# A change to a kernel

A Trainium2 kernel in raw Bass. Each change is traced through the code before it is run; then its result is given, and at the end why.

## The inputs

From the reference program:

~~~python
kernel_name = 'mk_gnn_preln_d4_gnn_r16_955f91'
~~~

The reference program's inputs, by name, type and shape:

~~~text
x: float32 [6250, 128]
src: int32 [200000]
dst: int32 [200000]
edge_attr_64: float32 [200000, 64]
edge_weight: float32 [200000]
edge_weight1: float32 [200000, 1]
node_vec1: float32 [6250, 1]
L0_gnn_W1: float32 [128, 128]
L0_gnn_b1: float32 [128]
L0_gnn_W2: float32 [128, 128]
L0_gnn_b2: float32 [128]
L1_gnn_Wq: float32 [128, 128]
L1_gnn_bq: float32 [128]
L1_gnn_Wk: float32 [128, 128]
L1_gnn_bk: float32 [128]
L1_gnn_Wv: float32 [128, 128]
L1_gnn_bv: float32 [128]
L1_gnn_We: float32 [64, 8]
L1_gnn_be: float32 [8]
L1_gnn_Wc1: float32 [1, 32]
L1_gnn_bc1: float32 [32]
L1_gnn_Wc2: float32 [32, 8]
L1_gnn_bc2: float32 [8]
L1_gnn_Wd1: float32 [1, 16]
L1_gnn_bd1: float32 [16]
L1_gnn_Wd2: float32 [16, 8]
L1_gnn_bd2: float32 [8]
L1_gnn_Wo: float32 [128, 128]
L1_gnn_bo: float32 [128]
L1_gnn_gamma: float32 [128]
L1_gnn_beta: float32 [128]
L2_gnn_w_self: float32 [128, 128]
L2_gnn_b_self: float32 [128]
L2_gnn_w_neigh: float32 [128, 128]
L2_gnn_b_neigh: float32 [128]
L3_gnn_W: float32 [128, 128]
L3_gnn_b: float32 [128]
~~~

## The kernel

This version passes the check below. Parts that the changes do not touch are left out, as marked.

~~~python
from contextlib import ExitStack
import concourse.bass as bass
from concourse import mybir
F32, F32R = mybir.dt.float32, mybir.dt.float32r
F16 = mybir.dt.float16
BF16 = mybir.dt.bfloat16
I16, I32 = mybir.dt.int16, mybir.dt.int32
ALU = mybir.AluOpType
ACT = mybir.ActivationFunctionType
AX = mybir.AxisListType
P = 128
N, E, D = 6250, 200000, 128
# ... lines 13 to 19 left out
WPB = P // WN
# ... lines 21 to 75 left out
HALF = P // 2
# ... lines 77 to 83 left out
    def __call__(self, ins, by=1):
# ... lines 85 to 98 left out
        self.columns, self.groups = -(-self.windows // P), -(-visits // P)
# ... lines 100 to 106 left out
def index_loads(nc, c, src, dst, edge_weight, sb):
# ... lines 108 to 111 left out
    x.pad, x.before = c.x[:, CG:CG + 2, :].bitcast(I32), c.x[0:1, CG + 3, 0:1].bitcast(I32)
    x.s_tables = c.early_sem("ix_tables")
    nf, rest, half = (E // P) // P, E // P % P, E % P
# ... lines 115 to 128 left out
    x.tails_here = c.L.dma(sp.dma_start(x.tail_row[rest:rest + 1, nf, 0:half], dst[whole * P:E].rearrange("(p e) -> p e", e=half)))
# ... lines 130 to 151 left out
    S.dma(pool.dma_start(c.ends_d[whole:whole + 1, 0:2 * P].rearrange("a (k e) -> a k e", k=2)[:, :, half:P], x.pad[0:1, :, half:P]))
    for k, a in enumerate((dst, src)):
        S.dma(pool.dma_start(c.ends_d[whole:whole + 1, k * P:k * P + half], a[whole * P:E].rearrange("(r e) -> r e", e=half)))
# ... lines 155 to 157 left out
    for d, a, k in ((c.dst_d, dst, 0), (c.weight_d, edge_weight, 1)):
        pad = x.pad[:, k, :] if k == 0 else x.pad[:, k, :].bitcast(F32)
        S.dma(pool.dma_start(d[whole + 1:CROWS, :], pad[0:left, :]))
        S.dma(pool.dma_start(d[whole:whole + 1, half:P], pad[0:1, half:P]))
        x.padded = S.dma(pool.dma_start(d[whole:whole + 1, 0:half], a[whole * P:E].rearrange("(r e) -> r e", e=half)))
    return x
def index_tables(nc, c, x, edges):
# ... lines 165 to 172 left out
    with ExitStack() as ctx:
# ... lines 174 to 305 left out
        def read(dest, i0, n, b, t, shift, scale=None):
            wait(ve, t)
            m = min(n * P, dest.shape[1] - i0 * P)
            if scale is None:
                freed[b] = V(ve.tensor_scalar(dest[:, i0 * P:i0 * P + m], ps[:, b, 0:m], shift, None, ALU.add))
            else:
                freed[b] = V(ve.tensor_scalar(dest[:, i0 * P:i0 * P + m], ps[:, b, 0:m], scale, shift, ALU.mult, ALU.add))
        short_tables(((by_rows.firstv_i, c.firstv_d), (by_rows.reg, c.regv_d), (by_rows.place, c.placev_d), (by_nodes.firstv_i, c.first_d), (by_nodes.reg, c.reg_d), (keys.reg, c.kreg_d)))
        edges.batches(0, 4)
        before = []
# ... lines 316 to 426 left out
        self.cti, self.reg, self.headi = sb("k_cti", [P, V2G], I32), sb("k_reg", [P, V2G], I32), sb("k_headi", [P, 1], I32)
        self.row, self.ci, self.cf = sb("k_row", [P, V2G]), sb("k_ci", [P, V2G], I32), sb("k_cf", [P, V2G])
        self.head, self.prev = sb("k_head", [P, 1]), sb("k_prev", [P, V2G])
        self.low, self.high, self.tid = sb("k_low", [P, V2G], I32), sb("k_high", [P, V2G], I32), sb("k_tid", [P, V2G])
        self.rel, self.junk = room[:, 0:V2G, :], sb("k_junk", [P, NB])
        self.ends = c.kw[:].rearrange("p k n -> p (k n)").bitcast(I32)[:, 0:V2G * (2 * P + 1)].rearrange("p (i e) -> p i e", e=2 * P + 1)
        self.sel = c.kw[:].rearrange("p k n -> p (k n)").bitcast(F32)[:, V2G * (2 * P + 1):V2G * (2 * P + 1) + P // UK * P].rearrange("p (l e) -> p l e", e=P)
        self.seg, self.pen = (c.x[:, k * CG:(k + 1) * CG, :] for k in range(2))
        self.flag = c.x[:, 2 * CG:3 * CG, :].bitcast(BF16).rearrange("p i (k e) -> p k i e", k=2)
        halves = room2[:].rearrange("p i e -> p (i e)")[:, 0:V2G * P].rearrange("p (k n) -> p k n", k=2)
        self.relh, self.penh = (halves[:, k, :].bitcast(dt).rearrange("p (i e) -> p i e", e=P) for k, dt in enumerate((F16, BF16)))
    def chain(self, *ins):
        for i in ins:
            m = self.c.V(i)
        wait(self.nc.vector, m)
        return m
    def places(self):
        nc, c, chain = self.nc, self.c, self.chain
        ve, tid_i = nc.vector, self.tid_i
        chain(ve.tensor_scalar(self.low[:], tid_i[:, 0:V2G], EB - 1, None, ALU.bitwise_and), ve.tensor_scalar(self.high[:], tid_i[:, 0:V2G], 4, None, ALU.arith_shift_right))
        chain(ve.scalar_tensor_tensor(out=self.tid[:], in0=self.low[:], scalar=float(VT), in1=self.high[:], op0=ALU.mult, op1=ALU.add),
              ve.tensor_tensor(self.fv[:], self.firsts, c.iota[:, 0:NB], ALU.add))
        for i in range(V2G):
            chain(ve.tensor_scalar(self.junk[:, 0:NB - 1], self.fv[:, 1:NB], self.tid[:, i:i + 1], None, ALU.is_le, ALU.add, accum_out=self.wt[:, i:i + 1]))
        chain(ve.tensor_tensor(self.ct[:], self.tid[:], self.wt[:], ALU.subtract), ve.tensor_scalar(self.w128[:], self.wt[:], float(P), None, ALU.mult))
        chain(ve.tensor_scalar(self.ct[:], self.ct[:], 0.0, NCH - 1.0, ALU.max, ALU.min))
        self.placed = chain(ve.tensor_copy(self.cti[:], self.ct[:]))
        chain(ve.tensor_scalar(self.reg[:], self.wt[:], 3.0 * KW, None, ALU.mult), ve.tensor_scalar(self.ci[:], self.cti[:], EG - 1, None, ALU.bitwise_and), ve.tensor_scalar(self.headi[:], tid_i[:, 0:1], HEADS - 1, None, ALU.bitwise_and),
              ve.tensor_copy(self.sel[:].rearrange("p l (v h) -> p l v h", h=HEADS), c.ident[:, :].rearrange("p (l v) -> p l v", v=UK).unsqueeze(3).to_broadcast([P, P // UK, UK, HEADS])))
        chain(ve.tensor_scalar(self.cf[:], self.ci[:], 1.0 - HEADS, None, ALU.mult), ve.tensor_scalar(self.head[:], self.headi[:], float(EG), None, ALU.mult))
        self.ready = chain(ve.scalar_tensor_tensor(out=self.row[:], in0=self.ct[:], scalar=float(HEADS), in1=self.cf[:], op0=ALU.mult, op1=ALU.add))
    def gather(self):
        pool = self.nc.gpsimd
        wait(pool, self.placed)
        for i in range(V2G):
            self.got = self.c.Q.dma(pool.indirect_dma_start(out=self.ends[:, i, :], out_offset=None, in_=self.c.ends_d[:, :], in_offset=bass.IndirectOffsetOnAxis(ap=self.cti[:, i:i + 1], axis=0)))
    def sources(self):
        ve = self.nc.vector
        wait(ve, self.got)
        return self.chain(ve.tensor_copy(self.rel, self.ends[:, :, P:2 * P]))
    def rows(self, ps):
        nc, c = self.nc, self.c
        ve, pe, V, T = nc.vector, nc.tensor, c.V, c.T
        rows_of = ps[:, 0:P // UK * V2G].rearrange("p (l i) -> p l i", i=V2G)
        wait(pe, (V.sem, V.n))
        for k in range(P // UK):
            t = T(pe.matmul(rows_of[:, k, :], self.sel[:, k, :], self.row[:], start=True, stop=True))
        wait(ve, t)
        whole = NG2 * UK // P * (P // UK)
        V(ve.tensor_scalar(c.index[:, 0:whole, UK].rearrange("p (i l) -> p l i", l=P // UK), rows_of[:, :, 0:V2G - 1], self.head[:, 0:1], None, ALU.add))
        wait(pe, self.chain(ve.tensor_scalar(c.index[:, whole:NG2, UK], rows_of[:, 0:NG2 - whole, V2G - 1], self.head[:, 0:1], None, ALU.add)))
    def masks(self):
        nc, c, chain = self.nc, self.c, self.chain
        ve, pool, S = nc.vector, nc.gpsimd, c.S
        ends, rel, relh, penh, seg, pen, flag, prev = self.ends, self.rel, self.relh, self.penh, self.seg, self.pen, self.flag, self.prev
        chain(ve.tensor_tensor(prev[:], ends[:, :, 2 * P], ends[:, :, 0], ALU.is_equal),
              ve.tensor_tensor(rel, ends[:, :, 0:P], self.w128[:, :].unsqueeze(2).to_broadcast([P, V2G, P]), ALU.subtract))
        chain(ve.tensor_scalar(relh, rel, -1.0, float(P), ALU.max, ALU.min), ve.tensor_scalar(seg, rel, 0.0, P - 1.0, ALU.max, ALU.min))
        chain(ve.tensor_tensor(pen, seg, rel, ALU.is_equal), ve.tensor_tensor(flag[:, 0, :, 1:P], seg[:, :, 1:P], seg[:, :, 0:P - 1], ALU.is_equal),
              ve.scalar_tensor_tensor(out=flag[:, 0, :, 0], in0=ends[:, :, 0], scalar=0.0, in1=prev[:], op0=ALU.is_ge, op1=ALU.mult))
        chain(ve.tensor_tensor(flag[:, 0, :, 1:P], flag[:, 0, :, 1:P], pen[:, :, 1:P], ALU.mult))
        m = chain(ve.tensor_scalar(penh, pen, -1.0, -NEG, ALU.add, ALU.mult), ve.tensor_scalar(flag[:, 1, :, :], flag[:, 0, :, :], -1.0, -NEG, ALU.add, ALU.mult))
        wait(pool, m)
        full = NV2 // P
        for d, t in ((c.rel_d, relh), (c.flag_d[0], flag[:, 0, :, :]), (c.flag_d[1], flag[:, 1, :, :]), (c.pen_d, penh)):
            S.dma(pool.dma_start(d[0:full * P, :].rearrange("(i p) e -> p i e", p=P), t[:, 0:full, :]))
            S.dma(pool.dma_start(d[full * P:NV2, :], t[0:NV2 - full * P, full, :]))
        return (S.sem, S.n)
class EdgeTerms:
    def __init__(self, nc, c, a, ctx):
        self.nc, self.c, self.a = nc, c, a
        def sb(name, shape, dt=F32):
            return ctx.enter_context(nc.sbuf_tensor("et_" + name, shape, dt))
        def psum(name, n=1):
            return ctx.enter_context(nc.psum_tensor("et_" + name, [P, n * 512], F32))
        self.attr, self.attrT = sb("attr", [P, ER, EGROUPS, EG * EF]), sb("attrT", [P, 2, EPAIRS, EG * P])
        self.dist, self.hid = sb("dist", [32 + 8, ER, 2, P]), sb("hid", [P, 2, 2, 2 * P])
        self.out_e, self.out_d = sb("out_e", [P, 2, EG * P]), sb("out_d", [P, 2, 2, P])
        self.we, self.wd, self.pick = sb("we", [P, 2, 32]), sb("wd", [P, 2, HEADS, EG]), sb("pick", [32 + 8, P])
        self.we2, self.wd2, self.wd1 = sb("we2", [P, HEADS]), sb("wd2", [P, HEADS]), sb("wd1", [32 + 8, HD])
        self.b8, self.bi, self.mk = sb("b8", [P, 1]), sb("bi", [P, 1], I32), sb("mk", [P, 2 * EG])
        self.be, self.bd2, self.bd1 = (sb(n, [P, 1]) for n in ("be", "bd2", "bd1"))
        self.ps_t = [psum(f"t{k}") for k in range(2)]
        self.ps_e, self.ps_h = psum("e", 2), psum("h", 2)
        self.s_wide, self.s_w, self.s_mk, self.s_z, self.s_wz, self.s_tr, self.s_trr, self.s_emm, self.s_dmm, self.s_hid, self.s_pick, self.s_re, self.s_rd, self.s_go = (c.early_sem("et_" + n) for n in ("wide", "w", "mk", "z", "wz", "tr", "trr", "emm", "dmm", "hid", "pick", "re", "rd", "go"))
        self.s_ste, self.s_std = ([c.early_sem(f"et_st{n}{k}") for k in range(2)] for n in "ed")
        self.s_attr, self.s_dist = ([c.early_sem(f"et_{n}{k}") for k in range(ER)] for n in ("attr", "dist"))
    def weights(self):
        nc, c, a, sp, pool, ve = self.nc, self.c, self.a, self.nc.sync, self.nc.gpsimd, self.nc.vector
        wide = {n: nc.dram_tensor("et_wide_" + n, shape, F32, kind="Internal").ap() for n, shape in (("be", (P // HEADS, HEADS)), ("bd2", (P // (HEADS * EG), HEADS, EG)), ("bd1", (P // HD, HD)))}
        wide2 = nc.dram_tensor("et_wide_wd2", (P // HD, HD * HEADS), F32, kind="Internal").ap()
        for n in ("be", "bd1"):
            sp.dma_start(wide[n], a["L1_gnn_" + n].rearrange("(a n) -> a n", a=1).to_broadcast(list(wide[n].shape))).then_inc(self.s_wide, 16)
        with nc.allow_non_contiguous_dma(reason="a short vector"):
            for k in range(EG):
                sp.dma_start(wide["bd2"][:, :, k:k + 1], a["L1_gnn_bd2"].rearrange("(g n a) -> g n a", g=1, a=1).to_broadcast([P // (HEADS * EG), HEADS, 1])).then_inc(self.s_wide, 16)
        sp.dma_start(wide2, a["L1_gnn_Wd2"].rearrange("k h -> (k h)").rearrange("(a n) -> a n", a=1).to_broadcast([P // HD, HD * HEADS])).then_inc(self.s_wide, 16)
        for k in range(2):
            sp.dma_start(self.we2[k * EF:(k + 1) * EF, :], a["L1_gnn_We"]).then_inc(self.s_w, 16)
            sp.dma_start(self.wd1[32 * k:32 * k + 8, :], a["L1_gnn_Wd1"].to_broadcast([8, HD])).then_inc(self.s_w, 16)
        self.load(0, 0)
        sp.wait_ge(self.s_wide, 16 * 7)
        with nc.allow_non_contiguous_dma(reason="short vectors"):
            sp.dma_start(self.be[:], wide["be"].rearrange("c (n a) -> (c n) a", a=1)).then_inc(self.s_w, 16)
            sp.dma_start(self.bd1[:], wide["bd1"].rearrange("c (n a) -> (c n) a", a=1)).then_inc(self.s_w, 16)
            sp.dma_start(self.bd2[:], wide["bd2"].rearrange("g h (n a) -> (g h n) a", a=1)).then_inc(self.s_w, 16)
            sp.dma_start(self.wd2[:], wide2.rearrange("c (k h) -> (c k) h", h=HEADS)).then_inc(self.s_w, 16)
        for k in range(1, ER):
            self.load(k, k)
        pool.memset(self.we[:], 0.0).then_inc(self.s_z, 1)
        pool.iota(self.bi[:], [[0, 1]], channel_multiplier=1).then_inc(self.s_z, 1)
        ve.wait_ge(self.s_z, 2)
        ve.tensor_scalar(self.bi[:], self.bi[:], 4, None, ALU.arith_shift_right).then_inc(self.s_mk, 1)
        ve.wait_ge(self.s_mk, 1)
        ve.tensor_copy(self.b8[:], self.bi[:]).then_inc(self.s_mk, 1)
        ve.wait_ge(self.s_mk, 2)
        ve.tensor_scalar(self.mk[:], c.iota[:, 0:2 * EG], self.b8[:, 0:1], None, ALU.is_equal).then_inc(self.s_mk, 1)
        pool.wait_ge(self.s_mk, 3)
        pool.wait_ge(self.s_w, 16 * 8)
        made = 0
        for k in range(2):
            rows, low = slice(k * EF, (k + 1) * EF), slice(32 * k, 32 * k + 8)
            for g in range(2):
                pool.tensor_copy(self.we[rows, g, g * HEADS:(g + 1) * HEADS], self.we2[rows, :]).then_inc(self.s_wz, 1)
                made += 1
                pool.wait_ge(self.s_wz, made)
            pool.tensor_tensor(self.wd[:, k, :, :], self.mk[:, k * EG:(k + 1) * EG].unsqueeze(1).to_broadcast([P, HEADS, EG]), self.wd2[:, :].unsqueeze(2).to_broadcast([P, HEADS, EG]), ALU.mult).then_inc(self.s_wz, 1)
            pool.wait_ge(self.s_wz, made + 1)
            pool.tensor_tensor(self.pick[low, :].rearrange("b (c k) -> b c k", k=HD), c.ident[low, low].unsqueeze(2).to_broadcast([8, 8, HD]), self.wd1[low, :].unsqueeze(1).to_broadcast([8, 8, HD]), ALU.mult).then_inc(self.s_wz, 1)
            made += 2
            pool.wait_ge(self.s_wz, made)
    def load(self, i, slot):
        sp, a = self.nc.sync, self.a
        sp.dma_start(self.attr[:, slot, :, :], a["edge_attr_64"][bass.DynSlice(i * EC * P, EC * P), :].rearrange("(g p r) k -> p g (r k)", p=P, r=EG)).then_inc(self.s_attr[slot], 16)
        dist = a["edge_weight1"][bass.DynSlice(i * EC * P, EC * P), :].rearrange("(s g c e) a -> g c s (e a)", s=2, g=2, e=P)
        for g in range(2):
            sp.dma_start(self.dist[32 * g:32 * g + 8, slot, :, :], dist[g]).then_inc(self.s_dist[slot], 16)
    def load_last(self, slot):
        sp, a = self.nc.sync, self.a
        first = (EBATCH - 1) * EC * P
        groups = (E - first) // (EG * P)
        rest = E - first - groups * EG * P
        sp.dma_start(self.attr[:, slot, 0:groups, :], a["edge_attr_64"][first:first + groups * EG * P, :].rearrange("(g p r) k -> p g (r k)", p=P, r=EG)).then_inc(self.s_attr[slot], 16)
        sp.dma_start(self.attr[0:rest // EG, slot, groups, :], a["edge_attr_64"][E - rest:E, :].rearrange("(p r) k -> p (r k)", r=EG)).then_inc(self.s_attr[slot], 16)
        ew = a["edge_weight1"].rearrange("e a -> (e a)")
        for chunk in range(0, EC, 8):
            lo = first + chunk * P
            n = min(8, (E - lo) // P)
            low = chunk // 8 % 2 * 32
            sp.dma_start(self.dist[low:low + n, slot, chunk // 16, :], ew[lo:lo + n * P].rearrange("(c e) -> c e", e=P)).then_inc(self.s_dist[slot], 16)
            if n < 8:
                sp.dma_start(self.dist[low + n:low + n + 1, slot, chunk // 16, 0:E - lo - n * P], ew[lo + n * P:E].rearrange("(c e) -> c e", c=1)).then_inc(self.s_dist[slot], 16)
    def store(self, i, par):
        sp, d = self.nc.sync, self.c.ed_d
        sp.wait_ge(self.s_rd, i + 2)
        sp.wait_ge(self.s_re, i + 2)
        sp.dma_start(d[bass.DynSlice(i * EC * HEADS, EC * HEADS), P:2 * P].rearrange("(s p) n -> p s n", p=P), self.out_d[:, par, :, :]).then_inc(self.s_std[par], 16)
        for m in range(EPAIRS):
            n = 2 * EG * HEADS
            sp.dma_start(d[bass.DynSlice(i * EC * HEADS + m * n, n), 0:P].rearrange("(q r) n -> q r n", r=EG), self.out_e[32 * m:32 * m + 2 * HEADS, par, :].rearrange("q (r n) -> q r n", r=EG)).then_inc(self.s_ste[par], 16)
    def move(self, i, slot, first=False, ahead=True):
        sp = self.nc.sync
        if not first:
            self.store(i - 1, (slot + 1) % 2)
        sp.wait_ge(self.s_pick, i + 1)
        sp.wait_ge(self.s_tr, EPAIRS * i + EPAIRS)
        if ahead:
            self.load(i + ER, slot)
    def moves(self, lo, hi):
        if lo == 0:
            for k in range(ER):
                self.move(k, k, first=k == 0)
            lo = ER
        if hi > lo:
            with self.nc.sync.Fori(lo // ER, hi // ER) as i:
                for k in range(ER):
                    self.move(ER * i + k, k)
    def last_moves(self):
        sp, n = self.nc.sync, EBATCH
        self.store(n - ER - 2, 1)
        sp.wait_ge(self.s_pick, n - ER)
        sp.wait_ge(self.s_tr, EPAIRS * (n - ER))
        self.load_last(0)
        for k in range(1, ER):
            self.move(n - 1 - ER + k, k, ahead=False)
        self.store(n - 2, 1)
        self.store(n - 1, 0)
        for par in range(2):
            turns = len(range(par, n, 2))
            sp.wait_ge(self.s_ste[par], 16 * EPAIRS * turns + 1)
            sp.wait_ge(self.s_std[par], 16 * turns + 1)
    def scalar(self):
        act = self.nc.scalar
        act.wait_ge(self.s_w, 16 * 8)
        for q in self.s_ste + self.s_std:
            act.sem_inc(q, 1)
        def hidden(i, par):
            act.wait_ge(self.s_pick, i + 1)
            act.wait_ge(self.s_dmm, i + 1)
            act.activation(self.hid[:, par, :, :], self.ps_h[:].rearrange("p (g n) -> p g n", g=2)[:, :, 0:2 * P], ACT.Relu, bias=self.bd1[:, 0:1], scale=1.0).then_inc(self.s_hid, 1)
# ... lines 627 to 633 stand in the diff
            act.activation(self.out_d[:, par, :, :], self.ps_e[:, 2 * P:4 * P].rearrange("p (s e) -> p s e", s=2), ACT.Identity, bias=self.bd2[:, 0:1], scale=1.0).then_inc(self.s_rd, 1)
        def copy(i, m, par):
            act.wait_ge(self.s_tr, EPAIRS * i + m + 1)
            if m == 0:
                act.wait_ge(self.s_emm, i + 1)
            act.copy(self.attrT[:, par, m, :], self.ps_t[m % 2][:]).then_inc(self.s_trr, 1)
        def batch(i, slot, turn, first=False, last=False):
            par = slot % 2
            copy(i, 0, par)
            copy(i, 1, par)
            if not first:
                read_e(i - 1, 1 - par, turn if par else turn - 1)
            copy(i, 2, par)
            copy(i, 3, par)
            read_d(i, par, turn)
            if not last:
                hidden(i + 1, 1 - par)
        hidden(0, 0)
        for k in range(ER):
            batch(k, k, k // 2, first=k == 0)
        with act.Fori(1, EBATCH // ER) as i:
            for k in range(ER):
                batch(ER * i + k, k, 2 * i + k // 2)
        batch(EBATCH - 1, 0, EBATCH // 2, last=True)
        read_e(EBATCH - 1, 0, EBATCH // 2)
    def hidden(self, i, slot, turn, last=False):
        pe = self.nc.tensor
        pe.wait_ge(self.s_dist[slot], 32 * turn + (80 if last else 32))
        pe.wait_ge(self.s_hid, i + 1)
        for g in range(2):
            low = slice(32 * g, 32 * g + 8)
            ins = pe.matmul(self.ps_h[:, g * 512:g * 512 + 2 * P], self.pick[low, :], self.dist[low, slot, :, :].rearrange("c s e -> c (s e)"), start=True, stop=True)
        ins.then_inc(self.s_pick, 1)
    def turn(self, i, slot, m):
        pe = self.nc.tensor
        pe.wait_ge(self.s_trr, EPAIRS * i + m + 1)
        rows = self.attr[:, slot, 2 * m:2 * m + 2, :].rearrange("p g (b n) -> p (g b) n", b=2)
        for r in range(EG):
            ins = pe.transpose(self.ps_t[m % 2][:, r * P:(r + 1) * P], rows[:, r, :], self.c.ident[:])
        ins.then_inc(self.s_tr, 1)
    def product(self, i, par):
        pe = self.nc.tensor
        pe.wait_ge(self.s_trr, EPAIRS * i + EPAIRS + 2)
        pe.wait_ge(self.s_re, i + 1)
        pe.wait_ge(self.s_rd, i + 2)
        pe.sem_inc(self.s_go, 1)
        for g in range(2):
# ... lines 681 to 687 stand in the diff
        pe.wait_ge(self.s_hid, i + 2)
        pe.wait_ge(self.s_re, i + 1)
        for g in range(2):
            ins = pe.matmul(self.ps_e[64 * g:64 * g + 64, 2 * P:4 * P], self.wd[:].rearrange("p c h r -> p (c h r)"), self.hid[:, par, g, :], start=True, stop=True)
        ins.then_inc(self.s_dmm, 1)
    def tensor(self, i, slot, turn, first=False, last=False, ahead_last=False):
        pe, par = self.nc.tensor, slot % 2
        pe.wait_ge(self.s_attr[slot], 16 * turn + (32 if last else 16))
        self.turn(i, slot, 0)
        self.turn(i, slot, 1)
        if not first:
            self.product(i - 1, 1 - par)
        self.turn(i, slot, 2)
        self.distances(i, par)
        self.turn(i, slot, 3)
        if not last:
            self.hidden(i + 1, (slot + 1) % ER, turn + (slot + 1) // ER, last=ahead_last)
    def batches(self, lo, hi):
        pe = self.nc.tensor
        if lo == 0:
            pe.wait_ge(self.s_wz, 8)
            for q in (self.s_trr, self.s_emm, self.s_dmm):
                pe.sem_inc(q, 2)
            for q in (self.s_re, self.s_rd, self.s_hid):
                pe.sem_inc(q, 1)
            self.hidden(0, 0, 0)
            for k in range(ER):
                self.tensor(k, k, 0, first=k == 0)
            lo = ER
        if hi > lo:
            with pe.Fori(lo // ER, hi // ER) as i:
                for k in range(ER):
                    self.tensor(ER * i + k, k, i)
    def last_batches(self):
        n = EBATCH
        for k in range(ER):
            self.tensor(n - 1 - ER + k, k, n // ER - 1, ahead_last=k == ER - 1)
        self.tensor(n - 1, 0, n // ER, last=True)
        self.product(n - 1, 0)
def pairs(keys):
    return keys.rearrange("p (v u) -> p v u", u=2)
def window_bank(ps, k):
    return ps[:, k * 512:k * 512 + WCOL]
def pairs_of_one_hots(ve, out, iota, keys, width, n=UV // 2):
    return ve.tensor_tensor(out, iota[:, 0:width, :].unsqueeze(1).to_broadcast([P, n, width, 2]), pairs(keys).unsqueeze(2).to_broadcast([P, n, width, 2]), ALU.is_equal)
class CountBuild:
    def __init__(self, nc, c, ctx):
        self.nc, self.c = nc, c
        self.row_hot = ctx.enter_context(nc.sbuf_tensor("ba_row", [P, 2, UV, VR, 2], BF16))
        self.hi_hot = ctx.enter_context(nc.sbuf_tensor("ba_hi", [P, 2, UV, NB, 2], BF16))
        self.packed = ctx.enter_context(nc.sbuf_tensor("ba_packed", [P, 2, UV, CW, 2], BF16))
        self.mov = ctx.enter_context(nc.sbuf_tensor("ba_mov", [P, HOTS // 2, NB, CW, 2], BF16))
        self.sta = ctx.enter_context(nc.sbuf_tensor("ba_sta", [P, HOTS // 2, P, 2], BF16))
        self.stage = ctx.enter_context(nc.sbuf_tensor("ba_stage", [P, 2, NB * HALF], F32))
        self.ps = ctx.enter_context(nc.psum_tensor("ba_ps", [P, BANKS * 512], F32))
        self.s_row, self.s_parts, self.s_hot, self.s_vis, self.s_evict, self.s_clear = (c.sem("ba_" + n) for n in ("row", "parts", "hot", "vis", "evict", "clear"))
        self.s_store = [c.sem(f"ba_store{k}") for k in range(2)]
    def start(self):
        ve, pe, act = self.nc.vector, self.nc.tensor, self.nc.scalar
        ve.sem_inc(self.s_hot, UNIT + 1)
        wait(pe, self.c.regs_stored)
        wait(act, self.c.regs_stored)
        pe.sem_inc(self.s_vis, HOTS)
        act.sem_inc(self.s_evict, 1)
        act.sem_inc(self.s_clear, SLOTS - 1)
        for k in range(SLOTS // QUADW):
            self.clear(k)
        for q in self.s_store:
            act.sem_inc(q, 1)
    def quad(self, k):
        return self.ps[:, k * QUADW * SLOT:(k + 1) * QUADW * SLOT].rearrange("p (t n) -> p t n", t=QUADW)[:, :, 0:CCOL]
    def clear(self, k):
        self.nc.scalar.activation(self.quad(k), self.c.iota2[:].rearrange("p n u -> p (n u)").rearrange("p (t n) -> p t n", t=QUADW), ACT.Copy, scale=0.0).then_inc(self.s_clear, QUADW)
    def hots(self, t, par):
        ve, c = self.nc.vector, self.c
        u, visits = slice(par * UV, (par + 1) * UV), bass.DynSlice(t, UNIT)
        row, hi, packed = self.row_hot[:, par, :, :, :], self.hi_hot[:, par, :, :, :], self.packed[:, par, :, :, :]
        ve.wait_ge(self.s_hot, t + 1)
        pairs_of_one_hots(ve, row, c.iota2, c.row[:, visits], VR, UV).then_inc(self.s_row, UNIT)
        pairs_of_one_hots(ve, hi, c.iota2, c.hi[:, visits], NB, UV).then_inc(self.s_parts, UNIT)
        ve.wait_ge(self.s_row, t + UNIT)
        ve.scalar_tensor_tensor(out=packed, in0=row[:, :, 0:CW, :], scalar=LOW, in1=row[:, :, CW:VR, :], op0=ALU.mult, op1=ALU.add).then_inc(self.s_parts, UNIT)
        ve.wait_ge(self.s_vis, t + UNIT)
        pairs_of_one_hots(ve, self.sta[:, u, :, :], c.iota2, c.lo[:, visits], P, UV)
        ve.wait_ge(self.s_parts, t * 2 + 2 * UNIT)
        ve.tensor_tensor(self.mov[:, u, :, :, :], hi.unsqueeze(3).to_broadcast([P, UV, NB, CW, 2]), packed.unsqueeze(2).to_broadcast([P, UV, NB, CW, 2]), ALU.mult).then_inc(self.s_hot, UNIT)
    def registers(self, unit):
# ... lines 775 to 777 left out
    def visits(self, t, unit, par, needed):
# ... lines 779 to 781 left out
        for k in range(UNIT):
# ... lines 783 to 785 left out
            pe.matmul(self.ps[:, bass.DynSlice(regs[k], CCOL)], self.sta[:, u, :, k % 2], self.mov[:, u, :, :, k % 2].rearrange("p h d -> p (h d)"), start=False, stop=True, skip_group_check=True).then_inc(self.s_vis, 1)
# ... lines 787 to 808 left out
        for par in range(2):
            act.wait_ge(self.s_store[par], 16 * (NBV // 2) + 1)
class WeightBuild:
# ... lines 812 to 822 left out
        self.more = c.x[:].rearrange("p b d -> p (b d)").rearrange("p (h n) -> p h n", h=2)
# ... lines 824 to 837 left out
    def clear(self, k):
        self.nc.scalar.activation(window_bank(self.ps, k), self.c.iota2[:].rearrange("p n u -> p (n u)")[:, 0:WCOL], ACT.Copy, scale=0.0).then_inc(self.s_clear, 1)
# ... lines 840 to 852 left out
    def visit(self, t, u, regs):
# ... lines 854 to 859 left out
        for k in range(3):
            ins = pe.matmul(self.ps[:, bass.DynSlice(place, WCOL)], self.sta[:, k, u // 2, :, u % 2], self.mov[:, u // 2, :, u % 2], start=False, stop=True, skip_group_check=True)
        if u % 2 == 1:
            ins.then_inc(self.s_vis, 2)
    def window_ends(self, b, half):
        return self.nc.values_load_multi_w_load_instructions(self.c.vend[0:1, bass.DynSlice(b * WPB + half * (WPB // 2), WPB // 2)], engines=(mybir.EngineType.Activation,), min_val=0, max_val=NVIS, skip_runtime_bounds_check_because="visit numbers by construction")[1]
    def evict(self):
        c, act = self.c, self.nc.scalar
        half = WPB // 2
        stages = [self.stage[:], self.more[:, 0, :], self.more[:, 1, :]]
        def block(b, place, turn):
            for k in range(WPB):
                par = (2 * place + k // half) % 3
                stage = stages[par]
                if k % half == 0:
                    ends = self.window_ends(b, k // half)
                    act.wait_ge(self.s_store[par], 16 * (4 * turn + (2 * place + k // half) // 3) + 1)
                act.wait_ge(self.s_vis, (ends[k % half] & TABLE) + self.ring)
                act.copy(stage[:, (k % half) * WCOL:(k % half + 1) * WCOL], window_bank(self.ps, k % WBANKS)).then_inc(self.s_evict, 1)
                act.wait_ge(self.s_evict, b * WPB + k + 2)
                self.clear(k % WBANKS)
                if k % half == half - 1:
                    act.dma_start(c.adw_d[bass.DynSlice(b, 1), :].rearrange("a (k p n) -> (a p) k n", k=WPB, n=WCOL)[:, k // half * half:(k // half + 1) * half, :], stage.rearrange("p (k n) -> p k n", n=WCOL)).then_inc(self.s_store[par], 16)
# ... lines 883 to 888 left out
        for par in range(3):
# ... lines 890 to 955 left out
    def inc(self, ins, by=1):
# ... lines 957 to 959 left out
class Norm:
# ... lines 961 to 972 left out
    def factors(self):
# ... lines 974 to 986 left out
        a = A(act.activation(rstd[:], mv[:, :, 1], ACT.Sqrt, bias=self.eps[:, 0:1], scale=1.0 / D))
# ... lines 988 to 992 left out
    def rows(self, dest, src, b, relu=True):
        self.nc.scalar.activation(dest[:, bass.DynSlice(b, 1), :].rearrange("p a d -> p (a d)"), src[:, bass.DynSlice(b, 1), :].rearrange("p a d -> p (a d)"), ACT.Relu if relu else ACT.Identity, bias=self.nbias[:, bass.DynSlice(b, 1)], scale=self.rstd[:, bass.DynSlice(b, 1)]).then_inc(self.s_rows, 1)
# ... lines 995 to 1004 left out
    def roots(self, b):
        return self.nc.scalar.activation(self.rstd[:, b], self.mv[:, b, 1], ACT.Sqrt, bias=self.eps[:, 0:1], scale=1.0 / D)
# ... lines 1007 to 1024 left out
class Gate:
    def __init__(self, nc, c, sb):
        CH = 32
        self.nc, self.c = nc, c
        self.hid, self.prod, self.sums = sb("ga_hid", [P, NB, CH]), sb("ga_prod", [P, NB, CH]), sb("ga_sums", [P, NB, HEADS])
# ... lines 1030 to 1035 left out
    def run(self):
        pool, hid, prod = self.nc.gpsimd, self.hid[:], self.prod[:]
# ... lines 1038 to 1040 left out
        self.chain(pool.tensor_tensor(hid, v.unsqueeze(2).to_broadcast(hid.shape), self.per_node(w1), ALU.mult))
        self.chain(pool.tensor_tensor(hid, hid, self.per_node(b1), ALU.add))
        self.chain(pool.tensor_scalar(hid, hid, 0.0, None, ALU.max))
        for h in range(HEADS):
            self.chain(pool.tensor_tensor(prod, hid, self.per_node(w2[:, :, h]), ALU.mult))
            n = hid.shape[2]
# ... lines 1047 to 1060 left out
    def inc(self, ins, by=1):
# ... lines 1062 to 1094 left out
class Split:
# ... lines 1096 to 1099 left out
    def rows(self, t):
        act, norm, q = self.nc.scalar, self.c.norm, self.q
        q.low.wait(act, t - 1)
        for k in range(7):
            b = 7 * t + k
            act.activation(self.h[:, t % 2, k, :], self.c.x[:, b, :], ACT.Relu, bias=norm.nbias[:, b:b + 1], scale=norm.rstd[:, b:b + 1]).then_inc(norm.s_rows, 1)
# ... lines 1106 to 1120 left out
        self.at = sb("cl_at", [P, 2])
class CountLayer:
# ... lines 1123 to 1125 left out
        self.at = rooms.at
# ... lines 1127 to 1154 left out
        at = self.at[:, k % 2:k % 2 + 1]
# ... lines 1156 to 1173 left out
    def merge(self, i, k):
# ... lines 1175 to 1178 left out
        if here(i, NB):
            q.aggT.wait(pe, i - 1)
            if self.e.self_term:
                q.own.wait(pe, i + 1)
                pe.matmul(opened[:, 0:P], self.own[:, k % 2, :], self.c.ident[:], start=True, stop=False, skip_group_check=True)
            ins = pe.matmul(opened[:, 0:P], agg, rows[:, P:2 * P], start=not self.e.self_term, stop=False, skip_group_check=True)
        if here(i - 1, NB):
            ins = pe.matmul(closed[:, 0:P], agg, rows[:, 0:P], start=False, stop=True, skip_group_check=True)
# ... lines 1187 to 1242 left out
def add_to_rows(c, bias):
    pool = c.nc.gpsimd
    return c.G(pool.tensor_tensor(c.x[:], c.x[:], bias.unsqueeze(1).to_broadcast([P, NB, D]), ALU.add))
def first_layer(nc, c, w, ctx):
# ... lines 1247 to 1272 left out
    def bias():
        wait(nc.gpsimd, rows_done)
        marks.append(add_to_rows(c, w.b2[:, :]))
    layer.pool(bias)
# ... lines 1277 to 1285 left out
def last_layer(nc, c, h, weights, tiles, aggT, banks, out):
# ... lines 1287 to 1293 left out
    def load(g, par, turn, last=False):
# ... lines 1295 to 1297 left out
    def agg(g, par, turn, last=False, first=False):
# ... lines 1299 to 1309 left out
    def scalar(g, par, turn, last=False):
# ... lines 1311 to 1314 left out
    def products(g, par, last=False):
# ... lines 1316 to 1320 left out
    def vector(g, par, turn, last=False):
# ... lines 1322 to 1331 left out
    for bias in weights.biases:
        wait(ve, c.V(ve.tensor_tensor(c.x[:], c.x[:], bias[:, :].unsqueeze(1).to_broadcast([P, NB, D]), ALU.add)))
# ... lines 1334 to 1364 left out
class GinEpilogue:
# ... lines 1366 to 1380 left out
    def read_middle(t, r, k):
# ... lines 1382 to 1384 left out
        q.midT.inc(act.activation(t.midT[:, k % 2, :], t.ps_mid[:, 0:P], ACT.Relu, bias=t.w.b1[:, 0:1], scale=1.0))
# ... lines 1386 to 1431 left out
def attention_layer(nc, c, a, following, out):
# ... lines 1433 to 1439 left out
    def alloc(ctx):
        def sb(name, shape, dt=F32):
            return ctx.enter_context(nc.sbuf_tensor("at_" + name, shape, dt))
        def psum(name, shape):
            return ctx.enter_context(nc.psum_tensor("at_" + name, shape, F32))
        return sb, psum
# ... lines 1446 to 1455 left out
    more = following()
# ... lines 1457 to 1489 left out
def project(nc, c, a, alloc, row, gathers, kp, v_d, h_d, x_d):
    ve, pe, act, pool, sp = nc.vector, nc.tensor, nc.scalar, nc.gpsimd, nc.sync
    V, T, A, G, L = c.V, c.T, c.A, c.G, c.L
    with ExitStack() as ctx:
        sb, psum = alloc(ctx)
# ... lines 1495 to 1497 left out
        sums = sb("gate", [P, NB, HEADS])
# ... lines 1499 to 1516 left out
        ps_t, ps_q = ([psum(f"ps{n}{k}", [P, 512]) for k in range(RT)] for n in "tq")
        ps_p = [psum(f"psp{k}", [P, 512]) for k in range(RP)]
# ... lines 1519 to 1531 left out
        def queries(q):
# ... lines 1533 to 1537 left out
            for b in members(q):
                ins = pe.matmul(ps_q[q % RT][:, (b % QUAD) * D:(b % QUAD + 1) * D], hT[:, b, :], wqvk[:, 0, :], start=True, stop=True, skip_group_check=True)
# ... lines 1540 to 1606 left out
        def add_biases(k):
            ve.wait_ge(s_t, SEVEN * (k + 1))
            for x, bias in ((h, bo), (c.x, beta)):
                x = x[:, k * SEVEN:(k + 1) * SEVEN, :]
                g = V(ve.tensor_tensor(x, x, bias[:, :].unsqueeze(1).to_broadcast([P, SEVEN, D]), ALU.add))
# ... lines 1612 to 1665 left out
def edge_scores(nc, c, alloc, gathers, kp, d_d, m_d):
    ve, pe, act, pool, sp = nc.vector, nc.tensor, nc.scalar, nc.gpsimd, nc.sync
    V, L = c.V, c.L
    with ExitStack() as ctx:
        sb, psum = alloc(ctx)
# ... lines 1671 to 1679 left out
        ps_k, ps_o = psum("psk", [P, KB * 512]), psum("pso", [P, 512])
        s_hot, s_k, s_kr, s_o, s_half, s_sc = (c.sem("sc_" + k) for k in ("hot", "k", "kr", "o", "half", "sc"))
# ... lines 1682 to 1745 left out
        def expand(par, r, u, place):
            at = place_of(r, u)
            for part in range(3):
                ins = pe.matmul(ps_k[:, at:at + KW], hot[:, par, sum(ROUNDS[:r]) + u, :], kp[:].rearrange("p j k n -> p (j k n)")[:, bass.DynSlice(place + part * KW, KW)], start=part == 0, stop=part == 2, skip_group_check=True)
            return ins
        def places_of(g, half):
            return nc.values_load_multi_w_load_instructions(kz[0:1, bass.DynSlice(g * UK + half * HK, HK)], engines=(mybir.EngineType.PE,), min_val=0, max_val=(NB - 1) * 3 * KW, skip_runtime_bounds_check_because="the table holds places by construction")[1]
# ... lines 1753 to 1774 left out
        def tensor_group(g, par, turn, building, first=False):
# ... lines 1776 to 1837 left out
        def vector_group(g, par, turn, ring, lap, building, first=False, last=False, ahead=True, next_built=True):
# ... lines 1839 to 1892 left out
        self.taken, self.through, self.ends_here = t("taken", [P, 1]), t("through", [P, 1]), t("ends_here", [P, 1])
# ... lines 1894 to 2014 left out
def segment_sums(nc, c, alloc, d_d, m_d, wsum_d, carries, ring, room, weights, rows):
    ve, pe, act, sp = nc.vector, nc.tensor, nc.scalar, nc.sync
    V, T, A = c.V, c.T, c.A
    with ExitStack() as ctx:
        sb, psum = alloc(ctx)
        TB, RB, PR = QUAD, 4, 4
        back = room.rearrange("p (r t e) -> p r t e", r=RB, t=TB)
        ps_c = psum("psc", [P, 512])
        ps_b = [psum(f"psb{k}", [P, 512]) for k in range(RB)]
# ... lines 2024 to 2099 left out
        for par in range(RB):
# ... lines 2101 to 2117 left out
    return sb("at", [P, NB], I32), sb("some", [P, NB]), sb("none", [P, NB]), sb("last", [P, NB]), sb("place_tmp", [P, 3, NB], I32), sb("end_places", [P, 2, NB])
def places_of_ends(nc, c, sb):
    ve, V = nc.vector, c.V
    at, some, none, last, tmp, c.end_places = c.ends_tiles
# ... lines 2122 to 2147 left out
        self.nc, self.c, self.a, self.alloc, self.row, self.d, self.ends, self.carries = nc, c, a, alloc, row, d, ends, carries
        self.parts, self.cast, self.room, self.sage, self.linear, self.tiles = parts, cast, room, sage, linear, tiles
# ... lines 2150 to 2154 left out
        sp, a, row, here = self.nc.sync, self.a, self.row, self.w_here
# ... lines 2156 to 2166 left out
def attention_output(nc, c, o, ctx):
    ve, pe, act, pool, sp = nc.vector, nc.tensor, nc.scalar, nc.gpsimd, nc.sync
    V, T = c.V, c.T
    at, some, none, placed = o.ends
    d, carries, sage, tiles, v, h, wo, gamma = o.d, o.carries, o.sage, o.tiles, o.v, o.h, o.wo, o.gamma
# ... lines 2172 to 2174 left out
    sb, psum = o.alloc(ctx)
# ... lines 2176 to 2178 left out
    ps_t = [psum(f"p3t{k}", [P, 1024]) for k in range(2)]
    ps_p = [psum(f"p3p{k}", [P, 1024]) for k in range(2)]
# ... lines 2181 to 2187 left out
    half = NB * HALF
    raw = [tiles[1][:, k * half:(k + 1) * half].rearrange("p (h n) -> p h n", n=HALF) for k in (0, 2, 1)]
# ... lines 2190 to 2243 left out
    def scalar():
        for t in range(turns + 2):
# ... lines 2246 to 2257 left out
            if 0 <= t - 1 < turns:
                q["factor"].wait(act, t)
                for b in range((t - 1) * SEVEN, t * SEVEN):
                    ins = act.activation(v[:, b, :], h[:, b, :], ACT.Identity, bias=ny.nbias[:, b:b + 1], scale=ny.rstd[:, b:b + 1])
# ... lines 2262 to 2266 left out
    def vector():
# ... lines 2268 to 2271 left out
        def scale(t):
# ... lines 2273 to 2307 left out
        for t in range(turns + 3):
            if t < turns:
                scale(t)
# ... lines 2311 to 2328 left out
    def biases():
        bias = sage.biases[0][:]
        w_here.wait(pool, loaded)
        wait(pool, c.G(pool.tensor_tensor(bias, bias, sage.biases[1][:], ALU.add)), rows_done)
        marks.append(add_to_rows(c, bias))
# ... lines 2334 to 2360 left out
        c.after = ctx
# ... lines 2362 to 2489 left out
~~~

## The check

Each version is built for the chip and then run in the instruction-level simulator with its race detector on. The run must end, and the outputs must be finite and agree with the reference within bounds. A version can fail by a data race, a semaphore race, a deadlock, NaN or inf, wrong values, a read of memory that it has not written, or a refusal by the build. The simulator fills memory that was never written with NaN and refuses most reads of bytes that still belong to an earlier tile.

## Change 1, to the kernel above

~~~diff
--- before.py
+++ after.py
@@ -627,7 +627,7 @@
         def read_e(i, par, turn):
             act.wait_ge(self.s_emm, i + 3)
             act.wait_ge(self.s_ste[par], 16 * EPAIRS * turn + 1)
-            act.activation(self.out_e[:, par, :].rearrange("q (p b r) -> q r b p", b=2, r=2), self.ps_e[:].rearrange("q (r n) -> q r n", r=2)[:, :, 0:2 * P].rearrange("q r (b p) -> q r b p", b=2), ACT.Identity, bias=self.be[:, 0:1], scale=1.0).then_inc(self.s_re, 1)
+            act.activation(self.out_e[:, par, :].rearrange("q (n r) -> q r n", r=2), self.ps_e[:].rearrange("q (r n) -> q r n", r=2)[:, :, 0:2 * P], ACT.Identity, bias=self.be[:, 0:1], scale=1.0).then_inc(self.s_re, 1)
         def read_d(i, par, turn):
             act.wait_ge(self.s_dmm, i + 3)
             act.wait_ge(self.s_std[par], 16 * turn + 1)
@@ -681,7 +681,7 @@
             for r in range(2):
                 half = slice(r * EF, (r + 1) * EF)
                 for m in range(EPAIRS):
-                    ins = pe.matmul(self.ps_e[32 * m:32 * m + 32, r * 512:r * 512 + 2 * P], self.we[half, g, :], self.attrT[half, par, m, g * 2 * P:(g + 1) * 2 * P], start=g == 0, stop=g == 1, skip_group_check=True)
+                    ins = pe.matmul(self.ps_e[32 * m:32 * m + 32, r * 512:r * 512 + 2 * P].rearrange("q (p b) -> q b p", b=2), self.we[half, g, :], self.attrT[half, par, m, g * 2 * P:(g + 1) * 2 * P].rearrange("k (b p) -> k b p", b=2), start=g == 0, stop=g == 1, skip_group_check=True)
         ins.then_inc(self.s_emm, 1)
     def distances(self, i, par):
         pe = self.nc.tensor
~~~

### Trace

1. The hunks.
 - Hunk 1, `read_e` on ScalarE: the output view of `out_e[:, par, :]` changes from `"q (p b r) -> q r b p"` to `"q (n r) -> q r n"` with r=2. The input view of `ps_e` loses its `(b p)` split. It touches PSUM `ps_e` (two banks), SBUF `out_e` and `s_re`.
 - Hunk 2, `product` on TensorE: the matmul output becomes `ps_e[...].rearrange("q (p b) -> q b p", b=2)`, and the moving operand gets `"k (b p) -> k b p"`. It touches `ps_e`, `attrT` and `we`. No semaphore, allocation or loop changes.

2. Sizes. `b8` is the partition shifted right by 4, so it runs 0 to 7, and it is compared with `c.iota[:, 0:2 * EG]`. The view `(p b r)` with b=r=2 over `EG * P` columns gives p=128 at EG=4. So `out_e[:, par, :]` has 512 columns and `ps_e` has 2·512.

3. Who fills `attrT`? `turn` views two groups as `"p g (b n) -> p (g b) n"` and transposes row r into `ps_t[m % 2][:, r * P:(r + 1) * P]`. `copy` moves that to `attrT[:, par, m, :]`. Column (2g+b)·128+p therefore holds partition p, group g, pair b. The partition half (64 rows each) picks the edge within the pair. For g=1 the slice is 256:512, and its new view [b, p] addresses 256+128b+p, which is the old streaming order exactly.

4. Where does each product land? The old column of bank r was 128b+p. The new one is 2p+b. Samples: (b=0,p=0) goes to 0, (b=1,p=0) to 1, (b=0,p=64) to 128, (b=1,p=127) to 255. This is a bijection onto 0..255, so nothing reaches the columns 256:512 that `distances` uses.

5. What does `read_e` store? Before, `out_e` position 4p+2b+r took bank r, column 128b+p. Now position 2n+r takes bank r, column n; with n=2p+b that is 4p+2b+r. Example b=1, p=5, r=0: the product lands in column 11 and is stored at 22; the old formula gives 20+2+0=22. Last element b=1, p=127, r=1: column 255, position 511; old 508+2+1=511. The values agree everywhere. `store` reads `"q (r n) -> q r n"` from the same bytes.

6. Does accumulation survive the stepped output? For each (r, m) the g=0 matmul has `start=g == 0` and writes all 256 columns in its 32-partition quadrant; the g=1 matmul uses the same output view. On the PSUM page of the Trainium skill, a start clears written bits over the bank and the quadrants written, and a strided output sets bits only on the columns it addresses. The 256 columns are set by g=0 and all added to by g=1. Different m lie in different quadrants and different r in different banks, so no start falls between g=0 and g=1 of one group. `distances` is issued before or after a whole `product`, and its own matmuls are single start-and-stop ones. A later start clears bits, not its data.

7. Are the operands legal? Output [32, 2, 128] steps 1 partition, then 1 and 2 elements; moving [64, 2, 128] steps 128 and 1. The shapes match, and 256 output columns stay inside one bank: r=0 spans 0..255 and r=1 spans 512..767. Partitions still come from dim 0. The dtype is F32 throughout. The Trainium skill warns that non-contiguous PSUM access slows matmuls; that is cost, not legality. ScalarE's output and input are both [128, 2, 256], one dim fewer than before, with an SBUF element step of 2 in fp32, aligned.

8. Could a slower matmul expose a race? `product(i)` waits `s_re >= i + 1` and `s_rd >= i + 2`. PE starts `s_re` at 1, so product(0) passes at 1 and product(1) needs `read_e(0)`, making 2. `read_e(0)` waits `s_emm >= 3`: 2 initial plus product(0). The increment is on the last matmul, and matmuls complete in program order, so all 16 have finished. A middle trip i=10 needs `s_emm` 13, again after product(10). The last, `read_e(EBATCH - 1)`, needs `EBATCH + 2`, supplied by the final `self.product(n - 1, 0)`. For bank 0, `distances` waits `s_re >= i + 1` and `s_hid >= i + 2`, untouched. In `batch` ScalarE's own reads follow in the queue.

9. Can `attrT[par]` be overwritten during the product? `copy` at m=0 waits `s_emm >= i + 1`, meaning product(i-2) is complete, which is the previous user of that parity. The read bytes are the same as before, so this is closed. `out_e[par]` is guarded by `s_ste[par] >= 16 * EPAIRS * turn + 1`; the new view covers the same 512 columns.

10. Weighing. The permutation moved from the evacuation to the matmul output, and steps 4 and 5 show the two changes cancel exactly. The riskiest new access is the step-2 PSUM write under accumulation; it is closed by `start=g == 0, stop=g == 1` on one identical view that covers all 256 columns. The residual risk is a builder objection to a stepped matmul output. The forecast is a pass.

Verdict before the run: it passes the check (chance of passing: 94 in 100).

### Result

The version passed the check. It also gave the right result on a Trainium2 chip.

## Why change 1 passed

A near version failed with a data race:

~~~text
PsumBankConflict: PSUM bank conflict (core 0): PE WRITE(et_e) and the earlier PE WRITE(et_e) both use PSUM bank 2, partitions 0-31, and nothing orders them: the earlier instruction is PE instruction #115 and engine PE is only synchronized with PE instructions through #104. PSUM collision: two Tensor Engine matmuls from different row tiles (stationary operands at SBUF partitions 0 and 64, tiling mode 64x32) write the same PSUM bank quadrant (partitions 0-31 and 0-31) without ordering. The PE array runs different row tiles of one tiling mode concurrently; on trn2 this is NRT error 1004 (PSUM_COLLISION) at 4 or more fp32 columns per matmul and silently wrong sums at 1-2 columns.
[cut]
~~~

From that version to this one (the hunks that bear on the fault; one other is left out):

~~~diff
--- before.py
+++ after.py
@@ -508,5 +508,5 @@
         self.be, self.bd2, self.bd1 = (sb(n, [P, 1]) for n in ("be", "bd2", "bd1"))
         self.ps_t = [psum(f"t{k}") for k in range(2)]
-        self.ps_e, self.ps_d, self.ps_h = psum("e"), psum("d"), psum("h", 2)
+        self.ps_e, self.ps_h = psum("e", 2), psum("h", 2)
         self.s_wide, self.s_w, self.s_mk, self.s_z, self.s_wz, self.s_tr, self.s_trr, self.s_emm, self.s_dmm, self.s_hid, self.s_pick, self.s_re, self.s_rd, self.s_go = (c.early_sem("et_" + n) for n in ("wide", "w", "mk", "z", "wz", "tr", "trr", "emm", "dmm", "hid", "pick", "re", "rd", "go"))
         self.s_ste, self.s_std = ([c.early_sem(f"et_st{n}{k}") for k in range(2)] for n in "ed")
@@ -676,4 +676,5 @@
         pe.wait_ge(self.s_trr, EPAIRS * i + EPAIRS + 2)
         pe.wait_ge(self.s_re, i + 1)
+        pe.wait_ge(self.s_rd, i + 2)
         pe.sem_inc(self.s_go, 1)
         for g in range(2):
@@ -681,12 +682,12 @@
                 half = slice(r * EF, (r + 1) * EF)
                 for m in range(EPAIRS):
-                    ins = pe.matmul(self.ps_e[32 * m:32 * m + 32, :].rearrange("q (p b r) -> q r b p", b=2, r=2)[:, r, :, :], self.we[half, g, :], self.attrT[half, par, m, g * 2 * P:(g + 1) * 2 * P].rearrange("k (b p) -> k b p", b=2), start=g == 0, stop=g == 1, skip_group_check=True)
+                    ins = pe.matmul(self.ps_e[32 * m:32 * m + 32, r * 512:r * 512 + 2 * P].rearrange("q (p b) -> q b p", b=2), self.we[half, g, :], self.attrT[half, par, m, g * 2 * P:(g + 1) * 2 * P].rearrange("k (b p) -> k b p", b=2), start=g == 0, stop=g == 1, skip_group_check=True)
         ins.then_inc(self.s_emm, 1)
     def distances(self, i, par):
         pe = self.nc.tensor
         pe.wait_ge(self.s_hid, i + 2)
-        pe.wait_ge(self.s_rd, i + 1)
+        pe.wait_ge(self.s_re, i + 1)
         for g in range(2):
-            ins = pe.matmul(self.ps_d[64 * g:64 * g + 64, 0:2 * P], self.wd[:].rearrange("p c h r -> p (c h r)"), self.hid[:, par, g, :], start=True, stop=True)
+            ins = pe.matmul(self.ps_e[64 * g:64 * g + 64, 2 * P:4 * P], self.wd[:].rearrange("p c h r -> p (c h r)"), self.hid[:, par, g, :], start=True, stop=True)
         ins.then_inc(self.s_dmm, 1)
     def tensor(self, i, slot, turn, first=False, last=False, ahead_last=False):
~~~

The easiest place to break is `product`. Its stationary operand `self.we[half, g, :]` starts at partition 0 for r=0 and at 64 for r=1, so the two r values are different row tiles. The output `self.ps_e[32 * m:32 * m + 32, r * 512:r * 512 + 2 * P]` sends r=0 to the first bank and r=1 to the second, and `psum("e", 2)` supplies both. The new `"q (p b) -> q b p"` view only permutes the 256 columns inside one bank.

The near version allocated `psum("e")` and chose r by `[:, r, :, :]` inside a `(p b r)` view. Both row tiles therefore interleaved in one bank, in the same quadrant for each m. The message reports this: stationary partitions 0 and 64, mode 64x32, bank 2, partitions 0-31. The rule comes from the message and the PSUM page: different row tiles of one tiling mode must not write one bank quadrant unordered.

Sharing the first bank with the distance product needs waits. `pe.wait_ge(self.s_rd, i + 2)` orders `product(i)` after `read_d(i)`, and `pe.wait_ge(self.s_re, i + 1)` orders `distances(i)` after `read_e(i - 1)`. The values agree because column 2p+b read back at 2(2p+b)+r gives 4p+2b+r, the old position.

The trace in hindsight. The forecast was right. Step 5 decided the values. Step 6 states the protecting fact, "different r in different banks", but uses it only for written bits; no step asks about row tiles.

Step 8 is incomplete at "product(0) passes at 1": that holds for the `s_re` wait alone, and the call also waits `s_rd >= 2`, and PE starts `s_rd` at 1, so `read_d(0)` must add one first. Its other counts hold: 16 matmuls, 3 for `read_e(0)`, 13 at i=10.

Step 10 names `start=g == 0, stop=g == 1` as what closes the riskiest access; the near run shows a row-tile collision instead, closed by `r * 512`. Its doubt about "a builder objection to a stepped matmul output" is settled by the pass, and the chip run also gave the right result.

To carry over. When a change moves or restrides matmul outputs whose stationary operands start at different partitions, check that different row tiles of one tiling mode still write different PSUM banks or quadrants, or are ordered, apart from checking the column permutation and the start flags.
